# A change to a kernel

A Trainium2 kernel in raw Bass. Each change is traced through the code before it is run; then its result is given, and at the end why.

## The inputs

From the reference program:

~~~python
kernel_name = 'mk_decoder_postln_d1_seqx_r4_3b5641'
~~~

The reference program's inputs, by name, type and shape:

~~~text
x: float32 [8, 512, 256]
ctx_1024: float32 [8, 512, 256]
L0_attn_w_qkv: float32 [768, 256]
L0_attn_w_proj: float32 [256, 256]
L0_attn_b_proj: float32 [256]
L0_attn_rel_bias_table: float32 [32, 16]
L0_ffn_centroids: float32 [8, 256]
L0_ffn_ln_g: float32 [8, 256]
L0_ffn_ln_b: float32 [8, 256]
L0_ffn_w1: float32 [8, 1024, 256]
L0_ffn_b1: float32 [8, 1024]
L0_ffn_w2: float32 [8, 256, 1024]
L0_ffn_b2: float32 [8, 256]
~~~

## The kernel

This version passes the check below. Parts that the changes do not touch are left out, as marked.

~~~python
import concourse.bass as bass
import numpy as np
from concourse import mybir
from concourse.alu_op_type import AluOpType as ALU
from contextlib import ExitStack
ACT = mybir.ActivationFunctionType
AX = mybir.AxisListType
F32 = mybir.dt.float32
F32R = mybir.dt.float32r
I32 = mybir.dt.int32
BF16 = mybir.dt.bfloat16
U32 = mybir.dt.uint32
B, N, C = 8, 512, 256
H, D = 16, 16
P = 128
NC = N // P
DC = C // P
G = H // 4
PAIRS = G // 2
EPS = 1e-5
E, F = 8, 1024
T_ALL = B * N
TILE = 384
TC = TILE // P
FULL_LIST = -(-T_ALL // TILE)
PLACES = FULL_LIST * TILE
MOST_TILES = FULL_LIST + E - 1
TILES = MOST_TILES + 4
LAG = 3
ROW = C + 1
# ... lines 31 to 36 stand in the diff
BAND = P + 2 * (FAR - 1)
SPAN = 2 * REACH + 1
PARTS_ROWS = 3 * D
CONST_ROW = 64
FAR_ROWS = 2 * NC
SHIFT_ROW = CONST_ROW + FAR_ROWS
ROWS = 96
SELF_SCALE = D ** -0.5
SAFE_SCORE, SAFE_BIAS = 40.0, 20.0
CROSS_SCALE = 1.0 / float(np.float32(np.sqrt(C)))
def bucket_of(rel):
    half = BUCKETS // 2
    exact = half // 2
    rp = np.abs(rel)
    large = exact + (np.log(np.maximum(rp, 1).astype(np.float32) / np.float32(exact))
                     / np.float32(np.log(MAX_DISTANCE / exact)) * np.float32(half - exact)).astype(np.int32)
    return (rel > 0) * half + np.where(rp < exact, rp, np.minimum(large, half - 1))
def band_of(c):
    lo, hi = P * c - (FAR - 1), P * c + P + FAR - 1
# ... lines 56 to 64 left out
def load_cross_slot(sp, scratch, kst, qst, b, g, loaded):
    for dst, name, order in ((kst, "ctx_parts", (0, 1, 0)), (qst, "x1_parts", (0, 0, 1))):
        for r, part in enumerate(order):
            src = scratch[name][bass.ds(b, 1), part, 64 * g:64 * g + 64].rearrange("o (h d) n -> d (o h) n", d=D)
            sp.dma_start(dst[D * r:D * r + D, 4 * g:4 * g + 4, :].bitcast(F32), src).then_inc(loaded, 16)
def self_attention(nc, io, scratch, kst, qst, vals, passed):
    sp_passed, pe_passed, dve_passed, pool_passed = passed
    ctx = ExitStack()
    sb = lambda name, shape, dt=F32: ctx.enter_context(nc.sbuf_tensor(name, shape, dt))
    sem = lambda name: ctx.enter_context(nc.semaphore(name))
    with ctx:
        probs = sb("probs", [P, 2, 4, N])
        vnat = sb("vnat", [P, NC, C])
        strip = sb("strip", [P, H, BAND])
# ... lines 79 to 87 left out
        general = sb("general", [1, NC + 1], I32)
# ... lines 89 to 94 left out
        xnat = sb("xnat", [P, NC, C])
# ... lines 96 to 122 left out
        with ExitStack() as c0:
# ... lines 124 to 132 left out
            with tmp:
# ... lines 134 to 146 left out
                def _(sp):
# ... lines 148 to 160 left out
                    sp.dma_start(scratch["zero"], qst[ROWS - 2:ROWS, 0:4, :].bitcast(F32)).then_inc(st_zero, 16)
                    sp.wait_ge(rel_sb, 1)
                    sp.dma_start(scratch["rel"][0], rel_row).then_inc(st_rel, 16)
                    sp.dma_start(scratch["rel"][1], rel_back).then_inc(st_rel, 16)
                    sp.wait_ge(st_rel, 32)
                    sp.dma_start(strip[:], bass.AP(scratch["rel"].tensor, 0, [[1, P], [SPAN, H], [1, BAND]])).then_inc(ld_strip, 16)
# ... lines 167 to 171 left out
                    sp.dma_start(xnat[:], io["x"][0].rearrange("(c p) n -> p c n", p=P)).then_inc(ld_rest, 16)
# ... lines 173 to 190 left out
                def _(dve):
                    dve.wait_ge(rel_mm, 1)
                    nc.vector.tensor_scalar(rel_row, ms[0][0:H, 0:SPAN], 1.0 / SELF_SCALE, None, ALU.mult)
                    nc.vector.tensor_scalar(rel_back, ms[1][0:H, 0:SPAN], 1.0 / SELF_SCALE, None, ALU.mult).then_inc(rel_sb, 1)
# ... lines 195 to 199 left out
                    for c in range(NC):
                        last = nc.vector.scalar_tensor_tensor(
                            out=far_lo_part[:, c, :].bitcast(F32R), in0=sc[c][0:H, :], scalar=1.0 / SELF_SCALE,
                            in1=far_hi_part[:, c, :], op0=ALU.mult, op1=ALU.subtract)
# ... lines 204 to 208 left out
                def _(pool):
# ... lines 210 to 212 left out
                    nc.gpsimd.partition_all_reduce(table_max, table_abs, BUCKETS, bass.bass_isa.ReduceOp.max).then_inc(table_done, 1)
                    pool.wait_ge(table_done, 1)
                    nc.gpsimd.tensor_scalar(table_big[:], table_max, SAFE_BIAS, 1e30, ALU.is_gt, ALU.mult)
        qk_mm, qk_hi, qk_lo, v_mm, v_nat, v_ready = (sem(n) for n in (
            "qk_mm", "qk_hi", "qk_lo", "v_mm", "v_nat", "v_ready"))
        st_parts = [sem("st_q"), sem("st_k")]
        ld_slot = [sem(f"ld_slot{g}") for g in range(G)]
        scored, biased, exped, summed, ot_read, on_ready = (sem(n) for n in (
            "scored", "biased", "exped", "summed", "ot_read", "on_ready"))
        turn1, norm1, norm2 = sem("turn1"), sem("norm1"), sem("norm2")
        out_mm, out_read, have_stat, have_mv, have_rstd, have_x1 = (sem(n) for n in (
            "out_mm", "out_read", "have_stat", "have_mv", "have_rstd", "have_x1"))
        xt_mm, xt_hi, xt_lo = sem("xt_mm"), sem("xt_hi"), sem("xt_lo")
        st_x1, st_xp = sem("st_x1"), [sem("st_xp0"), sem("st_xp1")]
        ld_xT, ld_xnat, xb_ready = sem("ld_xT"), sem("ld_xnat"), sem("xb_ready")
        ld_ctx, ctx_split, st_ctx = sem("ld_ctx"), sem("ctx_split"), sem("st_ctx")
        squared, norm_mm, norm_tiles, norm_read, norm_sided, norm_reduced, have_bound, flagged = (sem(n) for n in (
            "squared", "norm_mm", "norm_tiles", "norm_read", "norm_sided", "norm_reduced", "have_bound", "flagged"))
        shift_hi_ready = sem("shift_hi_ready")
        row_mm, row_max, turned_max, split_max, ld_shift = (sem(n) for n in (
            "row_mm", "row_max", "turned_max", "split_max", "ld_shift"))
        veps_ready, ctx_hi_ready = sem("veps_ready"), sem("ctx_hi_ready")
        far_cleared, pad_set, st_pad, ld_cross = (sem(n) for n in ("far_cleared", "pad_set", "st_pad", "ld_cross"))
# ... lines 236 to 242 stand in the diff
        UNITS = 4 * BLOCKS
        qkp = scratch["qk"]
        def batches(eng, body):
            body(0, False, True)
            with eng.Fori(1, B - 1) as b:
                body(b, True, True)
            body(B - 1, True, False)
        @block.sync
        def _(sp):
            def store_parts(b, i):
                for g in (2 * (i // 2), 2 * (i // 2) + 1):
                    wait(sp, ld_slot[g], SLOT_LOADS * b, sp_passed)
                wait(sp, qk_lo, 4 * b + i + 1, sp_passed)
                sp.dma_start(qkp[i % 2, :, P * (i // 2):P * (i // 2) + P].rearrange("s p n -> p s n"),
                             parts[i % 2][:].bitcast(F32)).then_inc(st_parts[i % 2], 16)
            def load_slot(b, g):
                wait(sp, scored, UNITS * (b - 1) + 16 * (g + 1), sp_passed)
                for s in st_parts:
# ... lines 261 to 267 left out
                sp.dma_start(qst[SHIFT_ROW:SHIFT_ROW + 2, 4 * g:4 * g + 4, :].bitcast(F32), scratch["zero"]).then_inc(ld_slot[g], 16)
# ... lines 269 to 278 left out
            def body(b, before, behind):
                wait(sp, flagged, b + 1, sp_passed)
                put_maxima(b)
                if before:
                    wait(sp, xb_ready, b, sp_passed)
                    sp.dma_start(xnat[:], io["x"][bass.ds(b, 1)].rearrange("o (c p) n -> p (o c) n", p=P)).then_inc(ld_xnat, 16)
# ... lines 285 to 289 left out
                if before:
                    wait(sp, have_x1, b, sp_passed)
                    sp.dma_start(scratch["x1"][bass.ds(b - 1, 1)].rearrange("o (c p) n -> p (o c) n", p=P), x1[:]).then_inc(st_x1, 16)
                wait(sp, ctx_split, b + 1, sp_passed)
                for part, src in enumerate((ctx_hi[:].bitcast(F32), ctxT[:])):
                    sp.dma_start(scratch["ctx_parts"][bass.ds(b, 1), part].rearrange("o (c p) n -> p (o c) n", p=P), src).then_inc(st_ctx, 16)
                if behind:
                    wait(sp, v_mm, 2 * (b + 2), sp_passed)
                    sp.dma_start(xT[:], io["xT"][bass.ds((b + 2) % B, 1)].rearrange("o (c p) n -> p (o c) n", p=P)).then_inc(ld_xT, 16)
                    load_slot(b + 1, 2)
                    wait(sp, st_ctx, 32 * (b + 1), sp_passed)
                    sp.dma_start(ctxT[:], io["ctxT"][bass.ds(b + 1, 1)].rearrange("o (c p) n -> p (o c) n", p=P)).then_inc(ld_ctx, 16)
                if before:
                    for i in (1, 0):
                        wait(sp, xt_lo, 2 * (b - 1) + 2 - i, sp_passed)
                        sp.dma_start(scratch["x1_parts"][bass.ds(b - 1, 1), :, P * i:P * i + P].rearrange("o s p n -> p (o s) n"), xparts[i][:].bitcast(F32)).then_inc(st_xp[i], 16)
# ... lines 306 to 309 left out
            far = scratch["far"]
# ... lines 311 to 314 left out
            sp.dma_start(strip_rows[:], bass.AP(scratch["rel"].tensor, H * SPAN, [[1, P], [SPAN, H], [1, BAND]])).then_inc(ld_strip_rows, 16)
# ... lines 316 to 321 left out
            batches(sp, body)
            sp.wait_ge(pad_set, 1)
            sp.dma_start(scratch["tokens"].rearrange("(p n) o -> p (n o)", p=P), pad).then_inc(st_pad, 16)
            sp.wait_ge(scored, UNITS * B)
# ... lines 326 to 328 left out
            for g in range(G):
                load_cross_slot(sp, scratch, kst, qst, 0, g, ld_cross)
            sp.wait_ge(have_x1, B)
            sp.dma_start(scratch["x1"][B - 1].rearrange("(c p) n -> p c n", p=P), x1[:]).then_inc(st_x1, 16)
            for i in (1, 0):
                wait(sp, xt_lo, 2 * (B - 1) + 2 - i, sp_passed)
                sp.dma_start(scratch["x1_parts"][B - 1, :, P * i:P * i + P].rearrange("s p n -> p s n"), xparts[i][:].bitcast(F32)).then_inc(st_xp[i], 16)
# ... lines 336 to 343 left out
        def _(pe):
            def scores(b, k):
# ... lines 346 to 348 left out
                for j in range(4):
                    h = 4 * g + j
                    wait(pe, exped, UNITS * b + 4 * k + j - 3)
                    nc.tensor.matmul(sc[j][:], kst[0:ROWS, h, P * c:P * c + P], qst[0:ROWS, h, :],
                                     start=True, stop=True).then_inc(scored, 1)
            def weigh(b, k):
# ... lines 355 to 358 left out
                pe.wait_ge(exped, UNITS * b + 4 * k + 4)
# ... lines 360 to 410 left out
            def find_maxima(b):
                flag = pe.value_load(general[0:1, NC:NC + 1], min_val=0, max_val=1)
                with pe.If(flag > 0):
                    wait(pe, exped, UNITS * b, pe_passed)
# ... lines 415 to 438 left out
            def body(b, before, behind):
# ... lines 440 to 468 left out
            flip_strip(strip, 0)
# ... lines 470 to 479 left out
            batches(pe, body)
# ... lines 481 to 486 left out
        def _(act):
            def exps(b, k):
                for j in range(4):
                    act.wait_ge(biased, UNITS * b + 4 * k + j + 1)
# ... lines 491 to 508 left out
            def body(b, before, behind):
# ... lines 510 to 519 left out
            for n in range(H):
                act.wait_ge(flipped, n + 1)
                nc.scalar.activation(strip[:, n, :], flip_banks[n % 4][:, 0:BAND], ACT.Copy).then_inc(flip_read, 1)
# ... lines 523 to 526 left out
            batches(act, body)
# ... lines 528 to 530 left out
        def _(dve):
            def add_band(b, k, heads):
                g, c = divmod(k, NC)
                lo, hi, at = band_of(c)
                for j in heads:
                    dve.wait_ge(scored, UNITS * b + 4 * k + j + 1)
                    nc.vector.tensor_tensor(sc[j][:, lo:hi], sc[j][:, lo:hi], strip[:, 4 * g + j, at:at + hi - lo],
                                            ALU.add).then_inc(biased, 1)
# ... lines 539 to 545 left out
            def divide_sums(b, g):
                dve.wait_ge(norm1, G * b + g + 1)
                half = normed[:, :, D * (g % 2):D * (g % 2) + D]
                nc.vector.tensor_tensor(half, turned[:, :, 0:D], rden[:].rearrange("p (q o) -> p q o", o=1).to_broadcast([P, 4 * NC, D]),
                                        ALU.mult).then_inc(norm2, 1)
# ... lines 551 to 563 left out
            def add_x(b, i):
                dve.wait_ge(out_mm, 2 * b + i + 1)
                dve.wait_ge(xb_ready, b + 1)
                wait(dve, have_x1, b)
                two = slice(2 * i, 2 * i + 2)
                nc.vector.tensor_tensor(xr[:, two, :], ms[i][:].rearrange("p (t c) -> p t c", t=2), xb[:, two, :], ALU.add).then_inc(out_read, 1)
# ... lines 570 to 577 left out
            def norm_x(b, i):
# ... lines 579 to 582 left out
                for t in range(2 * i, 2 * i + 2):
                    last = nc.vector.tensor_scalar(x1[:, t, :], xr[:, t, :], mv[:, t, 0:1], rstd[:, t:t + 1], ALU.subtract, ALU.mult)
# ... lines 585 to 592 left out
            def find_maxima(b):
                flag = dve.value_load(general[0:1, NC:NC + 1], min_val=0, max_val=1)
                with dve.If(flag > 0):
# ... lines 596 to 607 left out
                    nc.vector.tensor_scalar(shift_hi.bitcast(F32R), sc[0][0:H, :], -1.0, None, ALU.mult).then_inc(shift_hi_ready, 1)
                    dve.wait_ge(shift_hi_ready, b + 1)
                    nc.vector.scalar_tensor_tensor(out=shift_lo.bitcast(F32R), in0=sc[0][0:H, :], scalar=-1.0, in1=shift_hi,
                                                   op0=ALU.mult, op1=ALU.subtract).then_inc(split_max, 1)
# ... lines 612 to 616 left out
            def body(b, before, behind):
# ... lines 618 to 674 left out
            batches(dve, body)
# ... lines 676 to 686 left out
        def _(pool):
# ... lines 688 to 692 left out
            def x_and_bias(b):
                wait(pool, ld_xnat, 16 * b, pool_passed)
                wait(pool, out_read, 2 * b, pool_passed)
                nc.gpsimd.tensor_tensor(xb[:], xnat[:], bias_out[:].rearrange("p (o n) -> p o n", o=1).to_broadcast([P, NC, C]),
                                        ALU.add).then_inc(xb_ready, 1)
            def inverse_deviation(b):
                wait(pool, have_mv, 4 * (b + 1), pool_passed)
                nc.gpsimd.tensor_scalar(veps[:], mv[:, :, 1], EPS, None, ALU.add).then_inc(veps_ready, 1)
                wait(pool, veps_ready, b + 1, pool_passed)
                wait(pool, have_x1, b, pool_passed)
                nc.gpsimd.tensor_tensor(rstd[:], veps[:], minus_half[:], ALU.pow).then_inc(have_rstd, 1)
# ... lines 704 to 709 left out
            def decide(b):
                wait(pool, norm_read, b + 1, pool_passed)
                nc.gpsimd.tensor_tensor(norm_side[:], norm_max[:].rearrange("p (o t) -> p o t", o=1).to_broadcast([P, 2, NC + 1]),
                                        sides[:].rearrange("p (s o) -> p s o", o=1).to_broadcast([P, 2, NC + 1]), ALU.mult).then_inc(norm_sided, 1)
                wait(pool, norm_sided, b + 1, pool_passed)
                nc.gpsimd.partition_all_reduce(norm_all[:].rearrange("p s t -> p (s t)"), norm_side[:].rearrange("p s t -> p (s t)"),
                                               P, bass.bass_isa.ReduceOp.max).then_inc(norm_reduced, 1)
                wait(pool, norm_reduced, b + 1, pool_passed)
                nc.gpsimd.tensor_scalar(bound[:], norm_all[0:1, 0, :], norm_all[0:1, 1, NC:NC + 1], None, ALU.mult).then_inc(have_bound, 1)
                wait(pool, have_bound, b + 1, pool_passed)
                if not isinstance(b, int) or b > 0:
                    wait(pool, scored, UNITS * (b - 1) + 1, pool_passed)
                    wait(pool, biased, UNITS * (b - 1) + 1, pool_passed)
                nc.gpsimd.tensor_scalar(general[:], bound[:], table_big[0:1, 0:1], (SAFE_SCORE / SELF_SCALE) ** 2,
                                        ALU.add, ALU.is_gt).then_inc(flagged, 1)
            def body(b, before, behind):
                copy_v(b, G - 1)
                x_and_bias(b)
                if before:
                    inverse_deviation(b - 1)
                split_ctx(b)
                if behind:
                    for g in range(G - 1):
                        copy_v(b + 1, g)
                    decide(b + 1)
            decide(0)
            for g in range(G - 1):
# ... lines 737 to 743 stand in the diff
            nc.gpsimd.memset(qst[CONST_ROW:ROWS].bitcast(F32), 0.0).then_inc(far_cleared, 1)
            pool.wait_ge(far_cleared, 1)
            inverse_deviation(B - 1)
def weight_parts(memory):
    return [memory[:, H // 2 * i:H // 2 * (i + 1), :].rearrange("p (m a) n -> p m (a n)", m=2) for i in range(2)]
def cross_attention(nc, io, scratch, kst, qst, vals, raw0, plan, passed):
    sp_passed, pe_passed, dve_passed, pool_passed = passed
    ctx = ExitStack()
    sb = lambda name, shape, dt=F32: ctx.enter_context(nc.sbuf_tensor("x_" + name, shape, dt))
    sem = lambda name: ctx.enter_context(nc.semaphore("x_" + name))
    with ctx:
        probs = sb("probs", [P, 2, 4, N])
        vnat = sb("vnat", [P, NC, C])
        ident = sb("ident", [P, P])
        x1 = sb("x1", [P, NC, C])
        turned = sb("turned", [P, NC * 4, 32])
        normed = sb("normed", [P, NC * 4, 32])
        rden = sb("rden", [P, NC * 4])
# ... lines 762 to 774 left out
        general = sb("general", [1, 1], I32)
# ... lines 776 to 780 left out
        ids = sb("ids", [P, NC], I32)
# ... lines 782 to 789 left out
        place = sb("place", [P, NC])
        place_i = sb("place_i", [P, NC], I32)
# ... lines 792 to 834 left out
        decayed, weighed, dstep, chose, placed, st_ids, moved_on, st_x2 = (sem(n) for n in (
            "decayed", "weighed", "dstep", "chose", "placed", "st_ids", "moved_on", "st_x2"))
# ... lines 837 to 846 left out
        BLOCKS = G * NC
        UNITS = 4 * BLOCKS
# ... lines 849 to 852 left out
        def batches(eng, body):
            if eng is not nc.sync:
                eng.wait_ge(ld_ident, 16)
            body(0, False, True)
            eng.wait_ge(ld_later, LATER)
            with eng.Fori(1, B - 1) as b:
                body(b, True, True)
            body(B - 1, True, False)
        @block.sync
        def _(sp):
            def load_slot(b, g):
                wait(sp, scored, UNITS * (b - 1) + 16 * (g + 1), sp_passed)
                load_cross_slot(sp, scratch, kst, qst, b, g, ld_slot[g])
                sp.dma_start(qst[SHIFT_ROW:SHIFT_ROW + 2, 4 * g:4 * g + 4, :].bitcast(F32), scratch["zero"]).then_inc(ld_slot[g], 16)
            def put_maxima(b):
                flag = sp.value_load(general[0:1, 0:1], min_val=0, max_val=1)
                with sp.If(flag > 0):
                    wait(sp, split_max, b + 1, sp_passed)
                    sp.dma_start(scratch["shift"][0], shift_hi).then_inc(st_shift, 16)
                    sp.dma_start(scratch["shift"][1], shift_lo).then_inc(st_shift, 16)
# ... lines 873 to 875 left out
                    sp.dma_start(qst[SHIFT_ROW:SHIFT_ROW + 2].bitcast(F32), scratch["shift"]).then_inc(ld_shift, 16)
# ... lines 877 to 879 left out
            def store_x2(b):
                wait(sp, weighed, b + 1, sp_passed)
                sp.dma_start(scratch["x2"][bass.ds(b, 1)].rearrange("o (c p) n -> p (o c) n", p=P), x2[:]).then_inc(st_x2, 16)
            def body(b, before, behind):
                wait(sp, flagged, b + 1, sp_passed)
                put_maxima(b)
                if behind:
                    wait(sp, v_ready, G * (b + 1), sp_passed)
                    sp.dma_start(vnat[:], io["ctx"][bass.ds(b + 1, 1)].rearrange("o (c p) n -> p (o c) n", p=P)).then_inc(ld_v, 16)
                if before:
                    wait(sp, out_read, NC * b, sp_passed)
                    sp.dma_start(x1[:], scratch["x1"][bass.ds(b, 1)].rearrange("o (c p) n -> p (o c) n", p=P)).then_inc(ld_x1, 16)
                if behind:
                    for g in range(3):
                        load_slot(b + 1, g)
                if before:
                    store_x2(b - 1)
                if behind:
                    load_slot(b + 1, 3)
            sp.dma_start(x1[:], scratch["x1"][0].rearrange("(c p) n -> p c n", p=P)).then_inc(ld_later, 16)
            sp.dma_start(centroids[:], io["centroidsT"].rearrange("(c p) n -> p c n", p=P)).then_inc(ld_later, 16)
            sp.dma_start(number[:], io["number"]).then_inc(ld_later, 16)
            sp.dma_start(ids[:], io["ids"]).then_inc(ld_later, 16)
            sp.dma_start(steps[:], io["steps"]).then_inc(ld_later, 16)
            sp.dma_start(tile_no[:], io["tile_no"]).then_inc(ld_later, 16)
# ... lines 905 to 913 stand in the diff
        @block.tensor
        def _(pe):
            def scores(b, k):
                g, c = divmod(k, NC)
                if c == 0:
                    wait(pe, ld_slot[g], SLOT_LOADS * b)
                for j in range(4):
                    h = 4 * g + j
                    wait(pe, exped, UNITS * b + 4 * k + j - 3)
                    nc.tensor.matmul(sc[j][:], kst[0:ROWS, h, P * c:P * c + P], qst[0:ROWS, h, :],
                                     start=True, stop=True).then_inc(scored, 1)
            def weigh(b, k):
                g, c = divmod(k, NC)
                if c == 0:
                    pe.wait_ge(v_ready, G * b + g + 1)
                    wait(pe, ot_read, G * b + g - 1)
                pe.wait_ge(exped, UNITS * b + 4 * k + 4)
                for j in range(4):
                    last = nc.tensor.matmul(ot[g % 2][32 * j:32 * j + 32, :], vals[:, c, 4 * g + j, :],
# ... lines 933 to 963 left out
            def find_maxima(b):
                flag = pe.value_load(general[0:1, 0:1], min_val=0, max_val=1)
                with pe.If(flag > 0):
                    for g in range(G):
                        wait(pe, ld_slot[g], SLOT_LOADS * b)
                    wait(pe, exped, UNITS * b)
# ... lines 970 to 984 left out
            def body(b, before, behind):
# ... lines 986 to 1001 left out
            batches(pe, body)
# ... lines 1003 to 1011 left out
        def _(act):
            def exps(b, k):
                for j in range(4):
                    act.wait_ge(scored, UNITS * b + 4 * k + j + 1)
# ... lines 1016 to 1026 left out
            def body(b, before, behind):
# ... lines 1028 to 1033 left out
            batches(act, body)
            act.wait_ge(ld_w0, 32)
            act.wait_ge(scored, UNITS * B)
# ... lines 1037 to 1042 left out
        def _(dve):
            def normalise(b, g):
# ... lines 1045 to 1052 left out
                nc.vector.tensor_tensor(half, turned[:, :, 0:D], rden[:].rearrange("p (q o) -> p q o", o=1).to_broadcast([P, 4 * NC, D]),
                                        ALU.mult).then_inc(norm2, 1)
# ... lines 1055 to 1074 left out
            def norm_x(b):
# ... lines 1076 to 1078 left out
                for t in range(NC):
                    last = nc.vector.tensor_scalar(x2[:, t, 0:C], xr[:, t, :], mv[:, t, 0:1], rstd[:, t:t + 1], ALU.subtract, ALU.mult)
                last.then_inc(have_x2, 1)
            def choose(b):
# ... lines 1083 to 1094 left out
                nc.vector.scalar_tensor_tensor(out=rank[:], in0=worse[:], scalar=float(E), in1=every,
                                               op0=ALU.mult, op1=ALU.add).then_inc(dstep, 1)
                dve.wait_ge(dstep, DSTEPS * b + 3)
                nc.vector.tensor_reduce(expert[:], rank[:], AX.X, ALU.min).then_inc(dstep, 1)
                dve.wait_ge(dstep, DSTEPS * b + 4)
                nc.vector.tensor_tensor(chosen[:], every, expert[:].rearrange("p (t o) -> p t o", o=1).to_broadcast([P, NC, E]),
                                        ALU.is_equal).then_inc(chose, 1)
            def give_places(b):
                dve.wait_ge(pre_mm, b + 1)
                all_of = ms[1][:, NC * E:2 * NC * E].rearrange("p (t e) -> p t e", e=E)
                nc.vector.tensor_copy(counts[:, 0, :], counts[:, NC, :]).then_inc(dstep, 1)
                for t in range(NC):
                    dve.wait_ge(dstep, DSTEPS * b + 5 + t)
                    last = nc.vector.tensor_tensor(counts[:, t + 1, :], all_of[:, t, :], counts[:, t, :], ALU.add)
                    if t < NC - 1:
                        last.then_inc(dstep, 1)
                last.then_inc(moved_on, 1)
                dve.wait_ge(moved_on, 5 * b + 1)
                nc.vector.tensor_tensor(rank[:], ms[1][:, 0:NC * E].rearrange("p (t e) -> p t e", e=E), counts[:, 0:NC, :],
                                        ALU.add).then_inc(pre_read, 1)
                dve.wait_ge(pre_read, b + 1)
                nc.vector.tensor_tensor(worse[:], rank[:], chosen[:], ALU.mult).then_inc(moved_on, 1)
                dve.wait_ge(moved_on, 5 * b + 2)
                nc.vector.tensor_reduce(place[:], worse[:], AX.X, ALU.add).then_inc(moved_on, 1)
                dve.wait_ge(moved_on, 5 * b + 3)
                wait(dve, st_ids, 16 * NC * b)
                nc.vector.tensor_copy(place_i[:], place[:]).then_inc(placed, 1)
                dve.wait_ge(decayed, b + 1)
                nc.vector.tensor_scalar(decay[:], decay[:], 1.0, None, ALU.add).then_inc(moved_on, 1)
                dve.wait_ge(moved_on, 5 * b + 4)
                nc.vector.reciprocal(best[:], decay[:]).then_inc(moved_on, 1)
                dve.wait_ge(moved_on, 5 * b + 5)
                nc.vector.tensor_copy(x2[:, :, C], best[:]).then_inc(weighed, 1)
            def ctx_norms(b):
                wait(dve, ld_v, 16 * b)
                wait(dve, norm_read, b)
                for t in range(NC):
                    if t > 0:
                        dve.wait_ge(squared, NC * b + t)
                    nc.vector.tensor_tensor_reduce(junk[:], vnat[:, t, :], vnat[:, t, :], 1.0, 0.0, ALU.mult, ALU.add,
                                                   row_norm[:, t:t + 1]).then_inc(squared, 1)
                dve.wait_ge(squared, NC * (b + 1))
                wait(dve, norm_reduced, b)
                nc.vector.tensor_reduce(norm_max[:], row_norm[:], AX.X, ALU.max).then_inc(norm_read, 1)
            def find_maxima(b):
                flag = dve.value_load(general[0:1, 0:1], min_val=0, max_val=1)
                with dve.If(flag > 0):
                    wait(dve, turned_max, b)
                    for h in range(H):
# ... lines 1144 to 1147 left out
                    nc.vector.tensor_scalar(shift_hi.bitcast(F32R), sc[0][0:H, :], -1.0, None, ALU.mult).then_inc(shift_hi_ready, 1)
                    dve.wait_ge(shift_hi_ready, b + 1)
                    nc.vector.scalar_tensor_tensor(out=shift_lo.bitcast(F32R), in0=sc[0][0:H, :], scalar=-1.0, in1=shift_hi,
                                                   op0=ALU.mult, op1=ALU.subtract).then_inc(split_max, 1)
# ... lines 1152 to 1156 left out
            def make_plan():
# ... lines 1158 to 1164 left out
                link(nc.vector.tensor_tensor(t8[:], n_tiles[:].rearrange("o (m e) -> o m e", m=1).to_broadcast([1, E, E]), tri8[:], ALU.mult), 4)
# ... lines 1166 to 1170 left out
                link(nc.vector.tensor_tensor(t16b[:], t16[:], n_tiles[:].rearrange("o (m e) -> o m e", m=1).to_broadcast(shape), ALU.mult), 8)
                link(nc.vector.tensor_reduce(tile_s[:], t16b[:], AX.X, ALU.add), 9)
                link(nc.vector.tensor_tensor(tile_r[:], tile_no[:], tile_s[:], ALU.subtract), 10)
                link(nc.vector.tensor_scalar(tile_e[:], tile_e[:], float(E - 1), None, ALU.min), 11)
                link(nc.vector.tensor_scalar(tile_s[:], tile_e[:], float(FULL_LIST), None, ALU.mult), 12)
# ... lines 1176 to 1180 left out
            def body(b, before, behind):
# ... lines 1182 to 1200 left out
            batches(dve, body)
# ... lines 1202 to 1209 left out
        def _(pool):
# ... lines 1211 to 1215 left out
            def inverse_deviation(b):
                wait(pool, have_mv, NC * (b + 1), pool_passed)
                nc.gpsimd.tensor_scalar(veps[:], mv[:, :, 1], EPS, None, ALU.add).then_inc(veps_ready, 1)
                wait(pool, veps_ready, b + 1, pool_passed)
                wait(pool, have_x2, b, pool_passed)
                nc.gpsimd.tensor_tensor(rstd[:], veps[:], minus_half[:], ALU.pow).then_inc(have_rstd, 1)
            def decide(b):
                wait(pool, norm_read, b + 1, pool_passed)
                nc.gpsimd.partition_all_reduce(norm_all[:], norm_max[:], P, bass.bass_isa.ReduceOp.max).then_inc(norm_reduced, 1)
                wait(pool, norm_reduced, b + 1, pool_passed)
                if not isinstance(b, int) or b > 0:
                    wait(pool, scored, UNITS * (b - 1) + 1, pool_passed)
                    wait(pool, looked, b, pool_passed)
                nc.gpsimd.tensor_scalar(general[:], norm_all[0:1, 0:1], (SAFE_SCORE / CROSS_SCALE) ** 2 / C, None,
                                        ALU.is_gt).then_inc(flagged, 1)
            def list_tokens(b):
                wait(pool, st_ids, 16 * NC * b, pool_passed)
                nc.gpsimd.tensor_scalar(ids[:], ids[:], N, None, ALU.add).then_inc(ids_moved, 1)
                wait(pool, ids_moved, b + 1, pool_passed)
# ... lines 1235 to 1241 stand in the diff
                if before:
                    inverse_deviation(b - 1)
                if behind:
                    decide(b + 1)
                    for g in range(G - 1):
                        copy_v(b + 1, g)
                if before:
                    list_tokens(b - 1)
            decide(0)
# ... lines 1251 to 1261 stand in the diff
    ctx = ExitStack()
    sb = lambda name, shape, dt=F32: ctx.enter_context(nc.sbuf_tensor("f_" + name, shape, dt))
    sems = []
    def sem(name):
        sems.append(ctx.enter_context(nc.semaphore("f_" + name)))
        return sems[-1]
    two = lambda name, shape, dt=F32: [sb(f"{name}{s}", shape, dt) for s in range(2)]
    with ctx:
        raw = [raw0, sb("raw1", [P, 2, W_COLS])]
        (w_hi0, w_lo0), (w_hi1, w_lo1) = weight_parts(kst), weight_parts(qst)
        w_hi, w_lo = [w_hi0, w_hi1], [w_lo0, w_lo1]
        par = two("par", [P, PARAMS])
        rows = two("rows", [P, TC, ROW])
        get_ids = two("get_ids", [P, TC], I32)
        keep = two("keep", [P, TC, ROW])
        xn_hi = two("xn_hi", [P, DC, TILE], F32R)
        xn_lo = two("xn_lo", [P, DC, TILE], F32R)
        put_ids = sb("put_ids", [P, TC], I32)
        xhat = sb("xhat", [P, TC, C])
        xn = sb("xn", [P, DC, TILE])
        h = [sb(f"h{i}", [P, TILE]) for i in range(LAG + 1)]
        h_hi = [sb(f"h_hi{i}", [P, TILE], F32R) for i in range(LAG + 1)]
        h_lo = [sb(f"h_lo{i}", [P, TILE], F32R) for i in range(LAG + 1)]
        y = sb("y", [P, DC, TILE])
        gated = sb("gated", [P, TC, C])
        res = sb("res", [P, TC, C])
        normed = sb("normed", [P, TC, C])
        stats_in, stats_out = sb("stats_in", [P, TC, 6]), sb("stats_out", [P, TC, 6])
        mv_in, mv_out = sb("mv_in", [P, TC, 2]), sb("mv_out", [P, TC, 2])
        veps, rstd_in, rstd_out = sb("veps", [P, TC]), sb("rstd_in", [P, TC]), sb("rstd_out", [P, TC])
        minus_half = sb("minus_half", [P, TC])
        ident = sb("ident", [P, P])
        h_ps = [ctx.enter_context(nc.psum_tensor(f"f_h_ps{i}", [P, N], F32))[:, 0:TILE] for i in range(LAG + 1)]
        y_ps = [ctx.enter_context(nc.psum_tensor(f"f_y_ps{i}", [P, N], F32))[:, 0:TILE] for i in range(DC)]
        turn_ps = [ctx.enter_context(nc.psum_tensor(f"f_turn_ps{i}", [P, N], F32)) for i in range(DC)]
        ld_ident, rows_cleared = sem("ld_ident"), sem("rows_cleared")
        ld_get, gathered, ld_put = [sem("ld_get0"), sem("ld_get1")], [sem("gathered0"), sem("gathered1")], sem("ld_put")
        ld_w, ld_par = [sem("ld_w0"), sem("ld_w1")], [sem("ld_par0"), sem("ld_par1")]
        w_hi_ready, w1_lo_ready, w2_lo_ready = sem("w_hi_ready"), sem("w1_lo_ready"), sem("w2_lo_ready")
        st_in, mv_in_ready, veps_in, have_rstd_in, have_xhat, kept = (sem(n) for n in (
# ... lines 1302 to 1316 left out
            def _(pool):
                clear_share(pool, 1)
            @block.tensor
            def _(pe):
                clear_share(pe, 2)
            @block.scalar
            def _(act):
                clear_share(act, 3)
        block = ctx.enter_context(nc.Block())
        def tiles(eng, step, finish):
            step(0, 0, 0)
            step(1, 1, 0)
            count = eng.value_load(plan[0:1, 2, E - 1:E], min_val=E, max_val=MOST_TILES)
            with eng.Fori(1, MOST_TILES // 2 + 1) as pair:
                for s in range(2):
                    i = 2 * pair + s
                    with eng.If(count > i):
                        step(i, s, pair)
                    with eng.Else():
# ... lines 1336 to 1342 stand in the diff
        def _(sp):
            def where(i):
                return sp.value_load(plan[0:1, 1, bass.ds(i, 1)], min_val=0, max_val=E * FULL_LIST - 1)
            def expert_of(i):
                return sp.value_load(plan[0:1, 0, bass.ds(i, 1)], min_val=0, max_val=E - 1)
            def load_ids(i, s, n):
                wait(sp, gathered[s], 16 * TC * n, sp_passed)
                sp.dma_start(get_ids[s][:], list_of[bass.ds(where(i), 1)].rearrange("l p n -> (l p) n")).then_inc(ld_get[s], 16)
            def load_params(i, s):
                wait(sp, have_y, i - 1, sp_passed)
                sp.dma_start(par[s][:], io["params"][bass.ds(expert_of(i), 1)].rearrange("o p n -> (o p) n")).then_inc(ld_par[s], 16)
            def load_put(i):
                wait(sp, st_out, 16 * TC * i, sp_passed)
                sp.dma_start(put_ids[:], list_of[bass.ds(where(i), 1)].rearrange("l p n -> (l p) n")).then_inc(ld_put, 16)
            def step(i, s, n):
                load_params(i + 1, 1 - s)
                if not isinstance(i, int) or i > 0:
                    load_put(i - 1)
                load_ids(i + 2, s, n + 1)
                load_w(i + 2, s)
            def load_w(i, s):
# ... lines 1364 to 1366 left out
                for m in range(2):
                    sp.dma_start(raw[s][:, m, :], io["w_all"][bass.ds(e, 1), :, m].rearrange("o p n -> (o p) n")).then_inc(ld_w[s], 16)
# ... lines 1369 to 1374 left out
            sp.wait_ge(gathered[0], 16 * TC)
            sp.wait_ge(gathered[1], 16 * TC)
            load_w(1, 1)
            count = tiles(sp, step, finish)
            wait(sp, st_out, 16 * TC * count, sp_passed)
# ... lines 1380 to 1384 left out
        def _(pe):
# ... lines 1386 to 1411 left out
            def turn_in(i):
# ... lines 1413 to 1415 left out
                for d in range(DC):
                    for t in range(TC):
                        last = nc.tensor.transpose(turn_ps[d][:, P * t:P * t + P], xhat[:, t, P * d:P * d + P], ident[:])
                    last.then_inc(in_mm, 1)
            def turn_out(i):
# ... lines 1421 to 1423 left out
                for t in range(TC):
# ... lines 1425 to 1427 left out
                    if t % 2 or t == TC - 1:
# ... lines 1429 to 1444 left out
        def _(act):
# ... lines 1446 to 1472 left out
            def gate(i, s):
                for t in range(TC):
# ... lines 1475 to 1479 left out
                    if t % 2 or t == TC - 1:
# ... lines 1481 to 1494 left out
        def _(dve):
            for s in range(2):
                nc.vector.memset(rows[s][:], 0.0).then_inc(rows_cleared, 1)
            def norm_in(i, s, n):
                dve.wait_ge(gathered[s], 16 * TC * (n + 1))
                for t in range(TC):
                    nc.vector.bn_stats(stats_in[:, t, :], rows[s][:, t, 0:C]).then_inc(st_in, 1)
                wait(dve, st_in, TC * (i + 1), dve_passed)
                for t in range(TC):
# ... lines 1504 to 1508 left out
            def hat_in(i, s):
                dve.wait_ge(have_rstd_in, i + 1)
                wait(dve, in_mm, DC * i)
                for t in range(TC):
                    last = nc.vector.tensor_scalar(xhat[:, t, :], rows[s][:, t, 0:C], mv_in[:, t, 0:1], rstd_in[:, t:t + 1],
                                                   ALU.subtract, ALU.mult)
# ... lines 1515 to 1529 left out
            def norm_out(i, s):
                dve.wait_ge(have_gated, 2 * (i + 1))
                wait(dve, have_out, i)
                nc.vector.scalar_tensor_tensor(out=res[:], in0=keep[s][:, :, 0:C], scalar=2.0, in1=gated[:],
                                               op0=ALU.mult, op1=ALU.add).then_inc(have_res, 1)
                dve.wait_ge(have_res, i + 1)
                for t in range(TC):
                    nc.vector.bn_stats(stats_out[:, t, :], res[:, t, :]).then_inc(st_o, 1)
                wait(dve, st_o, TC * (i + 1), dve_passed)
                for t in range(TC):
                    nc.vector.bn_aggr(mv_out[:, t, :], stats_out[:, t, :]).then_inc(mv_out_ready, 1)
            def hat_out(i):
                dve.wait_ge(have_rstd_out, i + 1)
                wait(dve, st_out, 16 * TC * i)
                for t in range(TC):
                    last = nc.vector.tensor_scalar(normed[:, t, :], res[:, t, :], mv_out[:, t, 0:1], rstd_out[:, t:t + 1],
                                                   ALU.subtract, ALU.mult)
# ... lines 1547 to 1562 left out
                        low_in(i + 1, 1 - s)
                    if f == 6:
                        low_w1(i + 1, 1 - s)
                    if f == 7:
                        low_w2(i + 1, 1 - s)
            def finish(i, s):
                norm_out(i - 1, 1 - s)
                hat_out(i - 1)
            norm_in(0, 0, 0)
            hat_in(0, 0)
            keep_rows(0, 0)
            low_in(0, 0)
            tiles(dve, step, finish)
        @block.gpsimd
        def _(pool):
            def gather(i, s, n):
                wait(pool, ld_get[s], 16 * (n + 1), pool_passed)
                wait(pool, have_xhat, i - 1, pool_passed)
                wait(pool, kept, i - 1, pool_passed)
                for t in range(TC):
                    nc.gpsimd.indirect_dma_start(
                        out=rows[s][:, t, :], out_offset=None, in_=rows_of,
                        in_offset=bass.IndirectOffsetOnAxis(ap=get_ids[s][:, t:t + 1].bitcast(U32), axis=0),
                        bounds_check=T_ALL - 1, oob_is_err=False).then_inc(gathered[s], 16)
            def scatter(i):
                wait(pool, ld_put, 16 * (i + 1), pool_passed)
                wait(pool, have_out, i + 1, pool_passed)
                for t in range(TC):
                    nc.gpsimd.indirect_dma_start(
                        out=out_rows, out_offset=bass.IndirectOffsetOnAxis(ap=put_ids[:, t:t + 1].bitcast(U32), axis=0),
                        in_=normed[:, t, :], in_offset=None,
                        bounds_check=T_ALL - 1, oob_is_err=False).then_inc(st_out, 16)
            def rstd_of(i, mv, mv_ready, veps_ready, rstd, used, have_rstd):
                wait(pool, mv_ready, TC * (i + 1), pool_passed)
                nc.gpsimd.tensor_scalar(veps[:], mv[:, :, 1], EPS, None, ALU.add).then_inc(veps_ready, 1)
                wait(pool, veps_ready, i + 1, pool_passed)
                wait(pool, used, i, pool_passed)
                nc.gpsimd.tensor_tensor(rstd[:], veps[:], minus_half[:], ALU.pow).then_inc(have_rstd, 1)
                wait(pool, have_rstd, i + 1, pool_passed)
            def finish_rows(i):
                rstd_of(i, mv_out, mv_out_ready, veps_out, rstd_out, have_out, have_rstd_out)
                scatter(i)
            def step(i, s, n):
                rstd_of(i + 1, mv_in, mv_in_ready, veps_in, rstd_in, have_xhat, have_rstd_in)
                if not isinstance(i, int) or i > 0:
                    rstd_of(i - 1, mv_out, mv_out_ready, veps_out, rstd_out, have_out, have_rstd_out)
                gather(i + 2, s, n + 1)
                if not isinstance(i, int) or i > 0:
                    scatter(i - 1)
            pool.wait_ge(rows_cleared, 2)
            gather(0, 0, 0)
            gather(1, 1, 0)
            rstd_of(0, mv_in, mv_in_ready, veps_in, rstd_in, have_xhat, have_rstd_in)
            count = tiles(pool, step, lambda i, s: finish_rows(i - 1))
            for s in range(2):
                wait(pool, gathered[s], 16 * TC * ((count + 3 - s) // 2), pool_passed)
def decoder_layer(nc, io, scratch):
    with ExitStack() as stack:
        passed = [stack.enter_context(nc.semaphore(name + "_passed")) for name in ("sp", "pe", "dve", "pool")]
        plan = stack.enter_context(nc.sbuf_tensor("plan", [1, 3, TILES], I32))
# ... lines 1623 to 1625 left out
        self_attention(nc, io, scratch, kst, qst, vals, passed)
        raw0 = stack.enter_context(nc.sbuf_tensor("raw0", [P, 2, W_COLS], F32))
        cross_attention(nc, io, scratch, kst, qst, vals, raw0, plan, passed)
        expert_ffn(nc, io, scratch, kst, qst, raw0, plan, passed)
def shape_constants():
# ... lines 1631 to 1641 left out
        row = CONST_ROW + 2 * chunk
# ... lines 1643 to 1647 left out
    return dict(
# ... lines 1649 to 1652 left out
        first_place=number * PLACES, ids=(np.arange(NC)[None] * P + np.arange(P)[:, None] - N).astype(np.int32),
        steps=steps, tile_no=np.arange(TILES, dtype=np.float32)[None], tri8=np.tril(np.ones((E, E), np.float32))[None])
def lay_out(a):
    w_proj = a["L0_attn_w_proj"].T.reshape(PAIRS, 2, 4, D, C).transpose(0, 2, 1, 3, 4)
    chunks = lambda v: v.reshape(E, -1, P).transpose(0, 2, 1)
    w1 = a["L0_ffn_w1"].transpose(0, 2, 1).reshape(E, DC, P, F).transpose(0, 2, 1, 3).reshape(E, P, W_COLS)
    w2 = a["L0_ffn_w2"].transpose(0, 2, 1).reshape(E, FC, P, C).transpose(0, 2, 1, 3).reshape(E, P, W_COLS)
    return dict(
        x=a["x"], ctx=a["ctx_1024"], xT=a["x"].transpose(0, 2, 1), ctxT=a["ctx_1024"].transpose(0, 2, 1),
        w_qkvT=a["L0_attn_w_qkv"].T, w_projT=w_proj.reshape(PAIRS, P, C), b_proj=a["L0_attn_b_proj"],
        table=a["L0_attn_rel_bias_table"], centroidsT=a["L0_ffn_centroids"].T, w_all=np.stack([w1, w2], axis=2),
        params=np.concatenate([chunks(a[n]) for n in ("L0_ffn_ln_g", "L0_ffn_ln_b", "L0_ffn_b1", "L0_ffn_b2")], axis=2))
SCRATCH = dict(
    rel=[2, H, SPAN], zero=[2, 4, N], shift=[2, H, N], far=[NC, 2, H, N], qk=[2, 2, C, N], x1=[B, N, C],
    x1_parts=[B, 2, C, N], ctx_parts=[B, 2, C, N], x2=[B, N, ROW])
def kernel(**inputs):
    import concourse.bacc as bacc
    from concourse.bass_utils import run_bass_kernel_spmd
    arrays = {**shape_constants(), **lay_out({n: np.asarray(a) for n, a in inputs.items()})}
    arrays = {"in_" + n: np.ascontiguousarray(a) for n, a in arrays.items()}
    nc = bacc.Bacc("TRN2", target_bir_lowering=False, num_devices=1)
# ... lines 1674 to 1679 stand in the diff
~~~

## The check

Each version is built for the chip and then run in the instruction-level simulator with its race detector on. The run must end, and the outputs must be finite and agree with the reference within bounds. A version can fail by a data race, a semaphore race, a deadlock, NaN or inf, wrong values, a read of memory that it has not written, or a refusal by the build. The simulator fills memory that was never written with NaN and refuses most reads of bytes that still belong to an earlier tile.

## Change 1, to the kernel above

~~~diff
--- before.py
+++ after.py
@@ -31,6 +31,7 @@
 FC = F // P
 W_COLS = DC * F
 PARAMS = 2 * DC + FC + DC
+STEP = 16
 BUCKETS, MAX_DISTANCE = 32, 128
 FAR = 91
 REACH = P - 1 + FAR - 1
@@ -236,7 +237,7 @@
         block = ctx.enter_context(nc.Block())
         SLOT_LOADS = 7 * 16
         ROW_UNITS = H * NC
-        pad = xnat[:].rearrange("p c n -> p (c n)")[:, 0:E * PLACES // P].bitcast(I32)
+        pad = strip[:].rearrange("p h j -> p (h j)")[:, 0:STEP * E * PLACES // P].bitcast(I32)
         shift_hi = turned[0:H].rearrange("p q f -> p (q f)")
         shift_lo = onrm[0:H, PAIRS - 1, :]
         BLOCKS = G * NC
@@ -737,7 +738,7 @@
                 copy_v(0, g)
             pool.wait_ge(ld_rest, 16 * 5)
             batches(pool, body)
-            pool.wait_ge(xb_ready, B)
+            pool.wait_ge(biased, UNITS * B)
             nc.gpsimd.memset(pad, T_ALL).then_inc(pad_set, 1)
             pool.wait_ge(pad_set, 1)
             pool.wait_ge(scored, UNITS * B)
@@ -905,9 +906,9 @@
             sp.dma_start(tri8[:], io["tri8"]).then_inc(ld_later, 16)
             sp.dma_start(counts[:, NC, :], io["first_place"]).then_inc(ld_later, 16)
             sp.dma_start(first[:], io["first_place"][0:1]).then_inc(ld_later, 16)
-            batches(sp, body)
             for m in range(2):
                 sp.dma_start(raw0[:, m, :], io["w_all"][0, :, m]).then_inc(ld_w0, 16)
+            batches(sp, body)
             store_x2(B - 1)
             sp.wait_ge(st_x2, 16 * B)
             sp.wait_ge(st_ids, 16 * NC * B)
@@ -1235,7 +1236,7 @@
                 wait(pool, placed, b + 1, pool_passed)
                 for t in range(NC):
                     nc.gpsimd.indirect_dma_start(
-                        out=scratch["tokens"], out_offset=bass.IndirectOffsetOnAxis(ap=place_i[:, t:t + 1].bitcast(U32), axis=0),
+                        out=scratch["tokens"][:, 0:1], out_offset=bass.IndirectOffsetOnAxis(ap=place_i[:, t:t + 1].bitcast(U32), axis=0),
                         in_=ids[:, t:t + 1], in_offset=None).then_inc(st_ids, 16)
             def body(b, before, behind):
                 copy_v(b, G - 1)
@@ -1251,11 +1252,13 @@
             for g in range(G - 1):
                 copy_v(0, g)
             batches(pool, body)
-            inverse_deviation(B - 1)
-            for m in range(2):
+            def low_w0(m):
                 pool.wait_ge(w0_hi_ready, m + 1)
                 nc.gpsimd.tensor_tensor(w_lo0[:, m, :], raw0[:, m, :], w_hi0[:, m, :].bitcast(F32), ALU.subtract).then_inc(w0_lo_ready, 1)
                 pool.wait_ge(w0_lo_ready, m + 1)
+            low_w0(0)
+            inverse_deviation(B - 1)
+            low_w0(1)
             list_tokens(B - 1)
 def expert_ffn(nc, io, scratch, kst, qst, raw0, plan, passed):
     sp_passed, pe_passed, dve_passed, pool_passed = passed
@@ -1336,7 +1339,7 @@
                         with eng.If(count == i):
                             finish(i, s)
             return count
-        list_of = scratch["tokens"].rearrange("(l p n) o -> l p (n o)", p=P, n=TC)
+        list_of = scratch["tokens"][:, 0:1].rearrange("(l p n) o -> l p (n o)", p=P, n=TC)
         rows_of = scratch["x2"].rearrange("b n c -> (b n) c")
         out_rows = io["out"].rearrange("b n c -> (b n) c")
         @block.sync
@@ -1674,6 +1677,6 @@
     io = {n[3:]: nc.dram_tensor(n, a.shape, mybir.dt.from_np(a.dtype), kind="ExternalInput").ap() for n, a in arrays.items()}
     io["out"] = nc.dram_tensor("out", [B, N, C], F32, kind="ExternalOutput").ap()
     scratch = {n: nc.dram_tensor("s_" + n, shape, F32, kind="Internal").ap() for n, shape in SCRATCH.items()}
-    scratch["tokens"] = nc.dram_tensor("s_tokens", [E * PLACES, 1], I32, kind="Internal").ap()
+    scratch["tokens"] = nc.dram_tensor("s_tokens", [E * PLACES, STEP], I32, kind="Internal").ap()
     decoder_layer(nc, io, scratch)
     return run_bass_kernel_spmd(nc, [arrays], core_ids=[0]).results[0]["out"]
~~~

### Trace

1. The hunks in order.
 - `STEP = 16` is a new constant.
 - `pad` moves from `xnat` to `strip`, with `STEP` times the columns.
 - Pool's wait before `memset(pad, T_ALL)` changes from `xb_ready, B` to `biased, UNITS * B`.
 - In the cross block, the two `raw0` loads on `ld_w0` move ahead of `batches(sp, body)`.
 - The id scatter writes `scratch["tokens"][:, 0:1]`.
 - Pool's last part becomes `low_w0(0)`, `inverse_deviation(B - 1)`, `low_w0(1)`, `list_tokens(B - 1)`.
 - `list_of` takes column 0 of `tokens`.
 - `tokens` becomes `[E * PLACES, STEP]`.

2. Sizes. `FULL_LIST` = ceil(4096/384) = 11, `PLACES` = 4224, `E * PLACES` = 33792, and 33792/128 = 264 rows per partition. `pad` is 16*264 = 4224 columns. `BAND` = 128 + 2*90 = 308, so `strip` holds 16*308 = 4928 columns. The slice fits. `xnat` has only 1024, which explains the move. The store `"(p n) o -> p (n o)"` gives [128, 4224] on the DRAM side, equal to the source, contiguous on both sides, 16896 bytes a row. SBUF use does not grow.

3. Who still uses `strip` when Pool fills it? The readers shown are `flip_strip(strip, 0)` on PE and `add_band` on DVE. The writers are the `ld_strip` DMA and ACT's `activation(strip[:, n, :], ...)`. ACT waits `flipped, n + 1` before each overwrite. `add_band` increments `biased` once per head and block: 4 * 16 = 64 = `UNITS` per batch, matching ACT's `biased, UNITS * b + 4 * k + j + 1`. After eight batches the value is 512, and the last increment belongs to the last DVE read of `strip`. ScalarE and VectorE queues are strict FIFO, and the increments complete with their instructions. The DVE wait for the flipped strip is on a line left out. `strip_rows` is a separate name. A DVE row-maximum pass of batch 7 that read `strip` would stand before that batch's bands on the same queue. The printed accesses are closed by the new wait.

4. Does dropping `xb_ready, B` expose anything? It guarded `xnat` against the memset. The memset no longer touches `xnat`, and `add_x` has its own `dve.wait_ge(xb_ready, b + 1)`. Nothing else hangs on it.

5. Can the later `pad_set` close a cycle? Pool reaches the wait after body(7), which has run `copy_v(7, 3)`, `x_and_bias(7)` and `inverse_deviation(6)`. Bands of batch 7 need scores and `exped` from blocks before. `inverse_deviation(7)` serves the tail of batch 7. SP blocks on `pad_set` only after body(7), where it has issued the stores of batch 6 and both halves of `x1_parts`. The SP work behind it (cross slots, `x1` of batch 7) serves the tail, and already `sp.wait_ge(scored, UNITS * B)` stood next. The exact DVE interleave is left out. Nothing printed makes a band of batch 7 wait for SP or Pool tail work.

6. Is the pad DMA done before `strip` memory is reused by the cross block or `raw0`? The SP tail lines that would wait `st_pad` are left out. The store keeps its semaphore and its place on the queue, and the old source, `xnat`, was also freed at the same exit.

7. `raw0` loads early. `raw0` is allocated outside the cross context, so none of the cross buffers overlap it. Before `batches`, its only writer is this pair of DMAs. ACT waits `ld_w0, 32`, the total of both, so no partial count is used. `ld_later` is a different semaphore, so `LATER` is unchanged.

8. `low_w0(0)` now stands before `inverse_deviation(7)`. Could ACT need that rstd before it gives `w0_hi_ready`? ACT prints `batches(act, body)`, then `wait_ge(ld_w0, 32)`, then `wait_ge(scored, UNITS * B)`; the six lines after are left out. Those two waits are exactly what a copy from `raw0` into `kst` needs, so the high parts come there. If batch 7's decay stood ahead of the copy, it would hang on rstd, but its position is not printed and no printed line puts it first. `scored` reaching 512 needs Pool only up to `inverse_deviation(6)`, already issued. The cycle is not shown.

9. `low_w0(0)` writes the first half of `w_lo0`, heads 8 to 11 of `kst`. Does PE still read it? `w0_hi_ready` follows ACT's `scored` wait of 512, and that covers every score matmul. The operands are SBUF f32 on Pool, as before. `low_w0(1)` waits for 2 and stays in order. `inverse_deviation(7)` touches `veps`, `rstd`, `mv` and `minus_half` only, and DVE's tail waits for it without feeding the high copy on any printed line.

10. Scatter addressing. `place_i` holds expert * 4224 + rank, below 33792. Column 0 has row step 16 and offset 0, so index r must land at element 16r. The view keeps the row pitch in its access pattern. If the offset factor were the product of the view's trailing shape, it would be 1, and the ids would land in wrong rows with wrong values. The Trainium skill does not say how the factor is formed. A factor from the tensor's row length or the pattern's step gives 16, which is right. This is the riskiest point. Four-byte elements and one index per partition are unchanged, and places are unique, which the Trainium skill's DMA page requires of a scatter's destinations.

11. Reader. `list_of` groups `(n o)` with n step 16 and o of size 1. The merge carries no real second step. `load_cross_slot` already merges `(o h)` where o has size 1 and a pitch of 262144 against h's span of 32768, so size-1 dimensions merge without matching pitch. The result is [88, 128, 3] with steps 6144, 48, 16. Row l*384 + p*3 + n is the same place as before. The last dimension is strided. The Trainium skill's DMA page describes this as one descriptor per element: 384 of them over 16 engines, far below 65,535. It is slow but lowers.

12. Are all read tokens written? The pad store fills all 33792*16 words with 4096, then ids overwrite column 0. Unused places read 4096, above `bounds_check=T_ALL - 1`, and are skipped as before. SP still waits `st_ids, 16 * NC * B` before the block ends.

13. Weighing. Memory, counts and order close on printed lines. What remains is the factor for the sliced scatter target (wrong values if it is 1) and ACT's unseen tail (deadlock). The riskiest new access is the memset over `strip`, closed by `pool.wait_ge(biased, UNITS * B)`. The forecast is a pass.

Verdict before the run: it passes the check (chance of passing: 77 in 100).

### Result

The version was refused by the build.

~~~text
AssertionError: indirect_dma_start: the indexed AP [[16, 33792], [1, 1]] (in_ when in_offset is given, out when out_offset is given) must be contiguous. The chip reads each indexed row at base + index * (product of the sizes after the offset axis) and ignores the AP's strides. Index a contiguous view instead, for example flatten the tensor and multiply the indices by the real row stride.
  line 1254, in _: batches(pool, body)
  line 860, in batches: body(b, True, True)
  line 1250, in body: list_tokens(b - 1)
  line 1238, in list_tokens: nc.gpsimd.indirect_dma_start(
~~~

## Trying a fix

Step 10 names it: the message confirms offset factor 1 for `[[16, 33792], [1, 1]]`, from the sliced `out=scratch["tokens"][:, 0:1]`. One repair is a contiguous view plus indices times `STEP`. `place_i` feeds only this scatter on printed lines, so its copy is where the factor belongs.

~~~diff
--- before.py
+++ after.py
@@ -1120,5 +1120,5 @@
                 dve.wait_ge(moved_on, 5 * b + 3)
                 wait(dve, st_ids, 16 * NC * b)
-                nc.vector.tensor_copy(place_i[:], place[:]).then_inc(placed, 1)
+                nc.vector.tensor_scalar(place_i[:], place[:], float(STEP), None, ALU.mult).then_inc(placed, 1)
                 dve.wait_ge(decayed, b + 1)
                 nc.vector.tensor_scalar(decay[:], decay[:], 1.0, None, ALU.add).then_inc(moved_on, 1)
@@ -1237,5 +1237,5 @@
                 for t in range(NC):
                     nc.gpsimd.indirect_dma_start(
-                        out=scratch["tokens"][:, 0:1], out_offset=bass.IndirectOffsetOnAxis(ap=place_i[:, t:t + 1].bitcast(U32), axis=0),
+                        out=scratch["tokens"].rearrange("n (s o) -> (n s) o", o=1), out_offset=bass.IndirectOffsetOnAxis(ap=place_i[:, t:t + 1].bitcast(U32), axis=0),
                         in_=ids[:, t:t + 1], in_offset=None).then_inc(st_ids, 16)
             def body(b, before, behind):
~~~

The view becomes 540672 contiguous rows of one element, and place r is sent to element 16r, where `list_of` reads it. The largest index, 33791 * 16 = 540656, is below 2^24, so the fp32 product is exact. Counts and semaphores stay. The refusal came before `expert_ffn` was built, so its strided `list_of` load, with a trailing merge `(n o)`, may still be refused; ACT's unseen tail is a smaller risk. A pass is more likely than not. Chance of passing: 73 in 100.

The patched version was refused by the build.

~~~text
ValueError: Your last dimension for s_tokens ap.ap=[[16, 384]] isn't contiguous! This results in O(n) DMAs for 1 element each. Fix or silence with `dma_start(..., allow_slow_non_contiguous=True)` or `with nc.allow_non_contiguous_dma(reason=...)`, which add [1, 1] padding
  line 1632, in decoder_layer: expert_ffn(nc, io, scratch, kst, qst, raw0, plan, passed)
  line 1345, in expert_ffn: @block.sync
  line 1374, in _: load_ids(0, 0, 0)
  line 1353, in load_ids: sp.dma_start(get_ids[s][:], list_of[bass.ds(where(i), 1)].rearrange("l p n -> (l p) n")).then_inc(ld_get[s], 16)
~~~

### A second try, on top of the first

The first fault is gone: the build passed the scatter in `list_tokens` and stopped later, in `expert_ffn`, at a second fault of the change that the first one hid. `list_of` takes `scratch["tokens"][:, 0:1]`, so neighbouring ids lie `STEP` = 16 words apart. One list holds P * TC = 384 ids, and `load_ids(0, 0, 0)` gives the message's `[[16, 384]]`: every id is a run of one element. `load_put` reads the same view. One repair is to make the last dimension contiguous and keep the spacing. Allowing the slow form would silence the message and leave every id a run of one element. Loading all TC * STEP = 48 words per partition does it; the SBUF id tiles must then be that wide, and the gather and scatter must take every sixteenth column.

~~~diff
--- before.py
+++ after.py
@@ -1276,9 +1276,9 @@
         par = two("par", [P, PARAMS])
         rows = two("rows", [P, TC, ROW])
-        get_ids = two("get_ids", [P, TC], I32)
+        get_ids = two("get_ids", [P, TC * STEP], I32)
         keep = two("keep", [P, TC, ROW])
         xn_hi = two("xn_hi", [P, DC, TILE], F32R)
         xn_lo = two("xn_lo", [P, DC, TILE], F32R)
-        put_ids = sb("put_ids", [P, TC], I32)
+        put_ids = sb("put_ids", [P, TC * STEP], I32)
         xhat = sb("xhat", [P, TC, C])
         xn = sb("xn", [P, DC, TILE])
@@ -1340,5 +1340,5 @@
                             finish(i, s)
             return count
-        list_of = scratch["tokens"][:, 0:1].rearrange("(l p n) o -> l p (n o)", p=P, n=TC)
+        list_of = scratch["tokens"].rearrange("(l p n) o -> l p (n o)", p=P, n=TC)
         rows_of = scratch["x2"].rearrange("b n c -> (b n) c")
         out_rows = io["out"].rearrange("b n c -> (b n) c")
@@ -1586,5 +1586,5 @@
                     nc.gpsimd.indirect_dma_start(
                         out=rows[s][:, t, :], out_offset=None, in_=rows_of,
-                        in_offset=bass.IndirectOffsetOnAxis(ap=get_ids[s][:, t:t + 1].bitcast(U32), axis=0),
+                        in_offset=bass.IndirectOffsetOnAxis(ap=get_ids[s][:, STEP * t:STEP * t + 1].bitcast(U32), axis=0),
                         bounds_check=T_ALL - 1, oob_is_err=False).then_inc(gathered[s], 16)
             def scatter(i):
@@ -1593,5 +1593,5 @@
                 for t in range(TC):
                     nc.gpsimd.indirect_dma_start(
-                        out=out_rows, out_offset=bass.IndirectOffsetOnAxis(ap=put_ids[:, t:t + 1].bitcast(U32), axis=0),
+                        out=out_rows, out_offset=bass.IndirectOffsetOnAxis(ap=put_ids[:, STEP * t:STEP * t + 1].bitcast(U32), axis=0),
                         in_=normed[:, t, :], in_offset=None,
                         bounds_check=T_ALL - 1, oob_is_err=False).then_inc(st_out, 16)
~~~

Each partition now reads 48 contiguous words, all filled by the pad store, and column 16t holds the id of place l * 384 + p * 3 + t, as before. Both printed loads and both printed index uses match. The three wider tiles add 540 bytes per partition, which should fit. DMA counts and waits do not change. The risks left are a left-out use of the id tiles and the run itself, which no version has reached: ACT's unseen tail or a race on `strip`. Chance of passing: 80 in 100.

The patched version passed the check.

The run confirms that the patched version builds and agrees with the reference; it was not run on a chip. The patch cures both faults. It gives up the id loads through column 0: each now brings 48 words per partition, in tiles that are together 540 bytes per partition larger. The early `raw0` load and the `low_w0` order were tested only with the rest. The forecast's "the run itself, which no version has reached" is false: the starting kernel passed the check.

## Why change 1 failed

The first message gives the rule: an index is scaled by the product of the sizes after the offset axis and the AP's strides are ignored, so the indexed AP must be contiguous. In the starting kernel the same scatter names the whole `[E * PLACES, 1]` tensor, whose row step is that product.

The second rule comes from the second message: in a raw Bass kernel like this one, a plain DMA whose last dimension is strided is refused unless the slow form is asked for. With one word per row, the three ids of a partition lay side by side, and `list_of` ended in a contiguous dimension.

On a chip. The build refuses this version, so no program exists and nothing reaches a chip.

The trace in hindsight. Step 10 reached the right place and left it open. It worked out that a factor from "the product of the view's trailing shape" would be 1, then set beside it two unsupported alternatives, "the tensor's row length or the pattern's step", and named this the riskiest point. Step 13 turned that open question into a pass, and named the memset over `strip` as the riskiest new access, against step 10's own words. Neither step asked whether the builder would reject the AP. Step 12's "then ids overwrite column 0" takes the factor 16 for granted, so it does not hold for this scatter either.

Step 11 had the second fault in hand as well. It found that "The last dimension is strided" and closed with "It is slow but lowers". The descriptor count it gave bears on the limit per engine, not on whether the build accepts a strided last dimension, and the build refused the load.

One question, asked of each use of `tokens`, finds both: what relied on a row being one word? The scatter's scale did, and so did the contiguous run of ids. The other counts hold: 4224 pad columns within 4928, `biased` at 512, and the `list_of` steps 6144, 48 and 16.

To carry over. When a change pads or slices a DRAM tensor that `indirect_dma_start` indexes, compare the row pitch with the product of the sizes after the offset axis; if they differ, the build refuses it, and one repair is to put the stride into the indices over a contiguous view. Then check each plain DMA of that tensor: a strided last dimension is refused too unless the slow form is asked for, and loading whole rows and picking the column in SBUF avoids it.
